# Projection stage: double-buffered query/key halves, value tile placed in the attention buffer, and the store-completion semaphore carried into the attention stage

A Trainium2 kernel in raw Bass, reviewed for correctness before it was run.

## The reference

~~~python
import numpy as np
import jax
import jax.numpy as jnp
def _softmax(x, axis=-1):
    return jax.nn.softmax(x, axis=axis)
def _gelu(x):
    return jax.nn.gelu(x, approximate=True)
def _silu(x):
    return jax.nn.silu(x)
def _sigmoid(x):
    return jax.nn.sigmoid(x)
def _layernorm(x, axis=-1, eps=1e-05):
    m = jnp.mean(x, axis=axis, keepdims=True)
    v = jnp.var(x, axis=axis, keepdims=True)
    return (x - m) / jnp.sqrt(v + eps)
def _scatter_add(tgt, idx, src, axis=0):
    return tgt.at[idx].add(src)
def _segment_sum(src, seg, n):
    return jax.ops.segment_sum(src, seg, n)
kernel_name = 'mk_seq_preln_d1_jaxref_r8_6cd500'
def setup_inputs(seed: int=0):
    np.random.seed(seed)
    _w = jnp.asarray
    def _L0_attn_setup():
        import jax, jax.numpy as jnp
        import numpy as np
        import math
        E = 256
        H = 16
        HD = E // H // 2
        DEPTH = 12
        LAMBDA_INIT = 0.8 - 0.6 * math.exp(-0.3 * DEPTH)
        key = jax.random.key(seed)
        ks = jax.random.split(key, 9)
        s = 0.02
        return {'x': jax.random.normal(ks[0], (2, 256, E), jnp.float32), 'Wq': jax.random.normal(ks[1], (E, E), jnp.float32) * s, 'Wk': jax.random.normal(ks[2], (E, E), jnp.float32) * s, 'Wv': jax.random.normal(ks[3], (E, E), jnp.float32) * s, 'Wo': jax.random.normal(ks[4], (E, E), jnp.float32) * s, 'lq1': jax.random.normal(ks[5], (HD,), jnp.float32) * 0.1, 'lk1': jax.random.normal(ks[6], (HD,), jnp.float32) * 0.1, 'lq2': jax.random.normal(ks[7], (HD,), jnp.float32) * 0.1, 'lk2': jax.random.normal(ks[8], (HD,), jnp.float32) * 0.1}
    _L0_attn_in = _L0_attn_setup()
    def _L0_ffn_setup():
        import jax, jax.numpy as jnp
        import numpy as np
        HIDDEN = 256
        MOE_INTER = 128
        SHARED_INTER = 512
        N_EXPERTS = 16
        TOP_K = 2
        N_GROUP = 4
        TOPK_GROUP = 2
        NORM_TOPK_PROB = True
        ROUTED_SCALING = 1.0
        def relu2(x):
            r = jax.nn.relu(x)
            return r * r
        def _get_topk_indices(scores, e_bias):
            T, E = scores.shape
            s = scores + e_bias[None, :]
            gsz = E // N_GROUP
            group_scores = jax.lax.top_k(s.reshape(T, N_GROUP, gsz), 2)[0].sum(-1)
            group_idx = jax.lax.top_k(group_scores, TOPK_GROUP)[1]
            group_mask = jnp.zeros((T, N_GROUP), dtype=bool).at[jnp.arange(T)[:, None], group_idx].set(True)
            score_mask = jnp.repeat(group_mask, gsz, axis=1)
            masked = jnp.where(score_mask, s, 0.0)
            topk_indices = jax.lax.top_k(masked, TOP_K)[1]
            return jax.lax.stop_gradient(topk_indices)
        def _router(x_flat, router_weight, e_bias):
            logits = jnp.einsum('th,eh->te', x_flat.astype(jnp.float32), router_weight.astype(jnp.float32))
            scores = jax.nn.sigmoid(logits)
            topk_indices = _get_topk_indices(scores, e_bias)
            topk_weights = jnp.take_along_axis(scores, topk_indices, axis=1)
            if NORM_TOPK_PROB:
                topk_weights = topk_weights / (topk_weights.sum(-1, keepdims=True) + 1e-20)
            return (topk_indices, topk_weights * ROUTED_SCALING)
        key = jax.random.key(seed)
        ks = jax.random.split(key, 6)
        s = 0.02
        hidden_states = jax.random.normal(ks[0], (1, 256, HIDDEN), dtype=jnp.float32)
        router_weight = jax.random.normal(ks[1], (N_EXPERTS, HIDDEN), dtype=jnp.float32) * s
        e_bias = jnp.zeros((N_EXPERTS,), dtype=jnp.float32)
        w_up = jax.random.normal(ks[2], (N_EXPERTS, HIDDEN, MOE_INTER), dtype=jnp.float32) * s
        w_down = jax.random.normal(ks[3], (N_EXPERTS, MOE_INTER, HIDDEN), dtype=jnp.float32) * s
        shared_up = jax.random.normal(ks[4], (HIDDEN, SHARED_INTER), dtype=jnp.float32) * s
        shared_down = jax.random.normal(ks[5], (SHARED_INTER, HIDDEN), dtype=jnp.float32) * s
        return {'hidden_states': hidden_states, 'router_weight': router_weight, 'e_bias': e_bias, 'w_up': w_up, 'w_down': w_down, 'shared_up': shared_up, 'shared_down': shared_down}
    _L0_ffn_in = _L0_ffn_setup()
    _d = {'L0_attn_x': _L0_attn_in['x'], 'L0_attn_Wq': _L0_attn_in['Wq'], 'L0_attn_Wk': _L0_attn_in['Wk'], 'L0_attn_Wv': _L0_attn_in['Wv'], 'L0_attn_Wo': _L0_attn_in['Wo'], 'L0_attn_lq1': _L0_attn_in['lq1'], 'L0_attn_lk1': _L0_attn_in['lk1'], 'L0_attn_lq2': _L0_attn_in['lq2'], 'L0_attn_lk2': _L0_attn_in['lk2'], 'L0_ffn_router_weight': _L0_ffn_in['router_weight'], 'L0_ffn_e_bias': _L0_ffn_in['e_bias'], 'L0_ffn_w_up': _L0_ffn_in['w_up'], 'L0_ffn_w_down': _L0_ffn_in['w_down'], 'L0_ffn_shared_up': _L0_ffn_in['shared_up'], 'L0_ffn_shared_down': _L0_ffn_in['shared_down']}
    _x0 = _d['L0_attn_x']
    _d['L0_attn_x'] = jax.random.normal(jax.random.fold_in(jax.random.key(seed), 1), (4, 512, 256), dtype=_x0.dtype)
    del _x0
    return _d
def reference(L0_attn_x, L0_attn_Wq, L0_attn_Wk, L0_attn_Wv, L0_attn_Wo, L0_attn_lq1, L0_attn_lk1, L0_attn_lq2, L0_attn_lk2, L0_ffn_router_weight, L0_ffn_e_bias, L0_ffn_w_up, L0_ffn_w_down, L0_ffn_shared_up, L0_ffn_shared_down):
    def _L0_attn_ref(x, Wq, Wk, Wv, Wo, lq1, lk1, lq2, lk2):
        import jax, jax.numpy as jnp
        import numpy as np
        import math
        E = 256
        H = 16
        HD = E // H // 2
        DEPTH = 12
        LAMBDA_INIT = 0.8 - 0.6 * math.exp(-0.3 * DEPTH)
        b, t, e = x.shape
        scaling = HD ** (-0.5)
        q = (x @ Wq).reshape(b, t, 2 * H, HD).transpose(0, 2, 1, 3) * scaling
        k = (x @ Wk).reshape(b, t, 2 * H, HD).transpose(0, 2, 1, 3)
        v = (x @ Wv).reshape(b, t, H, 2 * HD).transpose(0, 2, 1, 3)
        scores = jnp.einsum('bhqd,bhkd->bhqk', q, k)
        causal = jnp.triu(jnp.full((t, t), -jnp.inf, dtype=jnp.float32), 1)
        aw = jax.nn.softmax((scores + causal).astype(jnp.float32), axis=-1)
        lam = jnp.exp(jnp.sum(lq1 * lk1)) - jnp.exp(jnp.sum(lq2 * lk2)) + LAMBDA_INIT
        aw = aw.reshape(b, H, 2, t, t)
        aw = aw[:, :, 0] - lam * aw[:, :, 1]
        attn = jnp.einsum('bhqk,bhkd->bhqd', aw, v)
        attn = attn * jax.lax.rsqrt(jnp.mean(attn * attn, axis=-1, keepdims=True) + 1e-05)
        attn = attn * (1.0 - LAMBDA_INIT)
        attn = attn.transpose(0, 2, 1, 3).reshape(b, t, H * 2 * HD)
        return attn @ Wo
    def _L0_ffn_ref(hidden_states, router_weight, e_bias, w_up, w_down, shared_up, shared_down):
        import jax, jax.numpy as jnp
        import numpy as np
        HIDDEN = 256
        MOE_INTER = 128
        SHARED_INTER = 512
        N_EXPERTS = 16
        TOP_K = 2
        N_GROUP = 4
        TOPK_GROUP = 2
        NORM_TOPK_PROB = True
        ROUTED_SCALING = 1.0
        def relu2(x):
            r = jax.nn.relu(x)
            return r * r
        def _get_topk_indices(scores, e_bias):
            T, E = scores.shape
            s = scores + e_bias[None, :]
            gsz = E // N_GROUP
            group_scores = jax.lax.top_k(s.reshape(T, N_GROUP, gsz), 2)[0].sum(-1)
            group_idx = jax.lax.top_k(group_scores, TOPK_GROUP)[1]
            group_mask = jnp.zeros((T, N_GROUP), dtype=bool).at[jnp.arange(T)[:, None], group_idx].set(True)
            score_mask = jnp.repeat(group_mask, gsz, axis=1)
            masked = jnp.where(score_mask, s, 0.0)
            topk_indices = jax.lax.top_k(masked, TOP_K)[1]
            return jax.lax.stop_gradient(topk_indices)
        def _router(x_flat, router_weight, e_bias):
            logits = jnp.einsum('th,eh->te', x_flat.astype(jnp.float32), router_weight.astype(jnp.float32))
            scores = jax.nn.sigmoid(logits)
            topk_indices = _get_topk_indices(scores, e_bias)
            topk_weights = jnp.take_along_axis(scores, topk_indices, axis=1)
            if NORM_TOPK_PROB:
                topk_weights = topk_weights / (topk_weights.sum(-1, keepdims=True) + 1e-20)
            return (topk_indices, topk_weights * ROUTED_SCALING)
        orig_shape = hidden_states.shape
        x = hidden_states.reshape(-1, HIDDEN)
        T = x.shape[0]
        topk_indices, topk_weights = _router(x, router_weight, e_bias)
        combine = jnp.zeros((T, N_EXPERTS), dtype=topk_weights.dtype).at[jnp.arange(T)[:, None], topk_indices].add(topk_weights)
        h1 = jnp.einsum('th,ehi->tei', x, w_up)
        a = relu2(h1) * combine[:, :, None]
        routed = jnp.einsum('tei,eih->th', a, w_down)
        shared = relu2(hidden_states @ shared_up) @ shared_down
        return routed.reshape(orig_shape) + shared
    x = L0_attn_x
    x = x + _L0_attn_ref(_layernorm(x, axis=-1), L0_attn_Wq, L0_attn_Wk, L0_attn_Wv, L0_attn_Wo, L0_attn_lq1, L0_attn_lk1, L0_attn_lq2, L0_attn_lk2)
    x = x + _L0_ffn_ref(_layernorm(x, axis=-1), L0_ffn_router_weight, L0_ffn_e_bias, L0_ffn_w_up, L0_ffn_w_down, L0_ffn_shared_up, L0_ffn_shared_down)
    return x
_drawn_inputs = setup_inputs
def setup_inputs(seed=0):
    import zlib
    import numpy as np
    out = dict(_drawn_inputs(seed))
    spreads = {'L0_ffn_e_bias': (0.0, 0.332)}
    factors = {'L0_attn_lq1': 8.0,
     'L0_attn_lk1': 8.0,
     'L0_attn_lq2': 7.392,
     'L0_attn_lk2': 6.792,
     'L0_ffn_router_weight': 4.368,
     'L0_ffn_w_up': 3.076,
     'L0_ffn_w_down': 2.812}
    for name, (base, spread) in spreads.items():
        noise = np.random.default_rng([zlib.crc32(name.encode()), seed]).standard_normal(out[name].shape)
        drawn = base * np.exp(spread * noise) if base else spread * noise
        out[name] = jnp.asarray(drawn.astype(out[name].dtype))
    for name, factor in factors.items():
        out[name] = (out[name] * factor).astype(out[name].dtype)
    return out
~~~

## The kernel before

This version passed the check below.

Parts that the change does not touch are left out, as marked.

~~~python
import math
from contextlib import ExitStack
from collections import namedtuple
import concourse.bass as bass
from concourse import mybir
F32 = mybir.dt.float32
F32R = mybir.dt.float32r
BF16 = mybir.dt.bfloat16
ALU = mybir.AluOpType
ACT = mybir.ActivationFunctionType
AX = mybir.AxisListType
P = 128
LAMBDA_INIT = 0.8 - 0.6 * math.exp(-0.3 * 12)
EPS = 1e-5
GROUPS = 4
MASKED = -2.0e38
FAR = -1.0e30
class Shapes:
    pass
class Tensors:
    pass
def named(found):
    return namedtuple("Named", sorted(found))(**found)
def allocator(nc, stack, where, block=""):
    def tensor(name, shape, dt=F32):
        where[name] = stack.enter_context(nc.sbuf_tensor(block + name, list(shape), dt))
    def banks(name, n):
        where[name] = [stack.enter_context(nc.psum_tensor(f"{block}{name}{i}", [P, 512], F32))
                                for i in range(n)]
    def sems(names):
        for name in names.split():
            where[name] = stack.enter_context(nc.semaphore(block + name))
    return tensor, banks, sems
def chained(eng, semaphore, base=0):
    count = [0]
    def link(ins):
        count[0] += 1
        ins.then_inc(semaphore, 1)
        eng.wait_ge(semaphore, base + count[0])
    link.count = count
    return link
def stand(eng, passed):
    eng.sem_inc(passed, 1)
def matmul3(pe, o, w, m, start=True, stop=True):
    pe.matmul(o, w[0], m[1], start=start, stop=False)
    pe.matmul(o, w[1], m[0], start=False, stop=False)
    return pe.matmul(o, w[0], m[0], start=False, stop=stop)
def entries(buf, first, n):
    return buf[:, bass.ds(first, n), :]
def entry(buf, at):
    return entries(buf, at, 1).rearrange("p a s -> p (a s)")
def load_kq(sp, D, K, S, i, j):
# ... lines 53 to 63 left out
STEP_LOADS = 1 + 4
def project(nc, D, K, S):
    B, T, E, TB, KC, G, HD, VD, VW = D.B, D.T, D.E, D.TB, D.KC, D.G, D.HD, D.VD, D.VW
    made = {}
    with ExitStack() as st:
        tensor, banks, sems = allocator(nc, st, made, "project_")
        tensor("w_raw", [P, 4, KC, E])
        tensor("w_h", [P, 3, KC, E], F32R)
        tensor("w_l", [P, 3, KC, E], F32R)
        tensor("x", [P, B * TB, E])
        tensor("xn", [P, TB, E])
        tensor("stats", [P, TB, 6])
        tensor("mv", [P, TB, 2])
        tensor("std", [P, TB])
        tensor("rstd", [P, TB])
        made["xT_h"], made["part_h"] = K.ffn_h[:, 0:KC, :], K.ffn_h[:, KC:KC + 4, :]
        made["xT_l"], made["part_l"] = K.ffn_l[:, 0:KC, :], K.ffn_l[:, KC:KC + 4, :]
        tensor("v", [P, G, TB, 2, VW])
        tensor("lam_in", [P, 4, HD])
        tensor("lam_pr", [P, 2, HD])
        tensor("lam_sum", [P, 2])
        tensor("lam_exp", [P, 2])
        banks("ps_t", KC)
        banks("ps_qk", 4)
        banks("ps_v", 2)
        w_loaded = [st.enter_context(nc.semaphore(f"w_loaded{n}")) for n in range(4)]
        x_loaded = [st.enter_context(nc.semaphore(f"x_loaded{n}")) for n in range(TB + B - 1)]
        sems("passed lam_loaded eps_set ident_set ones_set masks_set rings_set w_high w_low dve_step var_ready "
             "std_ready xn_ready xT_turned xTh_ready xTl_ready qk_done v_done ph_ready pl_ready "
             "v_copied parts_stored lam_dot lam_exped")
        M = named(made)
        LN_STEPS = 2 * TB
        STORED = (4 * KC + 1) * 16
        block = st.enter_context(nc.Block())
        @block.sync
        def _(sp):
            def store_parts(b, first=False):
                sp.wait_ge(M.ph_ready, 4 * b + 4)
                sp.wait_ge(M.pl_ready, 4 * b + 4 + 4)
                for m in range(KC):
                    steps = bass.ds(b * G + m * (G // KC), G // KC)
                    for dst, part, low in ((S.q, m, 2), (S.k, KC + m, 1)):
                        sp.dma_start(dst[steps, :, :, low].rearrange("g s r t -> (g s r) t").bitcast(F32),
                                     M.part_l[:, part, :].bitcast(F32)).then_inc(M.parts_stored, 16)
                        places = slice(0, 2) if low == 2 else slice(0, 3, 2)
                        sp.dma_start(dst[steps, :, :, places].rearrange("g s r c t -> (g s r) c t").bitcast(F32),
                                     M.part_h[:, part, :].bitcast(F32).unsqueeze(1).to_broadcast([P, 2, T])
                                     ).then_inc(M.parts_stored, 16)
                sp.wait_ge(M.v_copied, TB * b + TB + 4)
                sp.dma_start(S.v[bass.ds(b * G, G)].rearrange("g p w -> p g w"),
                             M.v[:, :].rearrange("p g t h w -> p g (t h w)")).then_inc(M.parts_stored, 16)
            for b in range(B):
                for t in range(TB) if b == 0 else (None,):
                    tiles = slice(t, t + 1) if b == 0 else slice(b * TB, (b + 1) * TB)
                    sp.dma_start(M.x[:, tiles], S.x.rearrange("b (t p) e -> p (b t) e", p=P)[:, tiles]
                                 ).then_inc(x_loaded[t if b == 0 else TB - 1 + b], 16)
            store_parts(0)
            store_parts(1)
            sp.wait_ge(M.rings_set, 2)
            for j in range(D.RING):
                load_kq(sp, D, K, S, j, j)
                if j < D.RING - 1:
                    load_v(sp, K, S, j, j)
            store_parts(2)
            store_parts(3)
            sp.wait_ge(M.parts_stored, STORED * B + 16)
        @block.scalar
        def _(act):
            for n, w in enumerate((S.wq, S.wk, S.wv, S.wo)):
                act.dma_start(M.w_raw[:, n], w.rearrange("(c p) n -> p c n", p=P)).then_inc(w_loaded[n], 16)
            for n, v in enumerate((S.lq1, S.lk1, S.lq2, S.lk2)):
                act.dma_start(M.lam_in[:, n, :], v.partition_broadcast(P)).then_inc(M.lam_loaded, 16)
            act.wait_ge(M.eps_set, 1)
            def high(n):
                act.wait_ge(w_loaded[n], 16)
                act.copy(M.w_h[:, n] if n < 3 else K.wo_h[:, :, :], M.w_raw[:, n]).then_inc(M.w_high, 1)
            def spread(b):
                act.wait_ge(M.var_ready, b + 1)
                act.activation(M.std[:, :], M.mv[:, :, 1], ACT.Sqrt, bias=K.eps_col[:, 0:1]
                               ).then_inc(M.std_ready, 1)
            def turned_high(b):
                act.wait_ge(M.xT_turned, b + 2)
                act.wait_ge(M.v_done, b + 1)
                for c in range(KC):
                    act.copy(M.xT_h[:, c, :], M.ps_t[c][:, :]).then_inc(M.xTh_ready, 1)
            def parts_high(b):
                act.wait_ge(M.parts_stored, STORED * b + 16)
                for c in range(4):
                    act.wait_ge(M.qk_done, 4 * b + c + 1)
                    act.activation(M.part_h[:, c, :], M.ps_qk[c][:, :], ACT.Copy,
                                   scale=D.SCALE if c < KC else 1.0).then_inc(M.ph_ready, 1)
            def values(b):
                act.wait_ge(M.v_done, b + 2)
                for t in range(TB):
                    act.copy(M.v[:, :, t, :, 0:VD],
                             M.ps_v[t // 2][:, (t % 2) * E:(t % 2 + 1) * E].rearrange(
                                 "p (g h d) -> p g h d", g=G, d=VD)).then_inc(M.v_copied, 1)
            spread(0)
            for n in range(4):
                high(n)
            act.wait_ge(M.ones_set, 1)
            turned_high(0)
            with act.Fori(0, B - 1) as b:
                spread(b + 1)
                parts_high(b)
                turned_high(b + 1)
                values(b)
            parts_high(B - 1)
            values(B - 1)
            act.wait_ge(M.lam_dot, 1)
            act.activation(M.lam_exp[:, :], M.lam_sum[:, :], ACT.Exp).then_inc(M.lam_exped, 1)
        @block.gpsimd
        def _(pool):
            pool.sem_inc(M.parts_stored, 16)
            pool.sem_inc(M.v_copied, 4)
            pool.sem_inc(M.v_done, 1)
            pool.sem_inc(M.xT_turned, 1)
            pool.sem_inc(M.xTl_ready, KC)
            pool.sem_inc(M.pl_ready, 4)
            pool.memset(K.eps_col[:, :], EPS).then_inc(M.eps_set, 1)
            pool.memset(K.ident[:, :], 1.0).then_inc(M.ident_set, 1)
            pool.wait_ge(M.ident_set, 1)
            pool.affine_select(out=K.ident[:, :], in_=K.ident[:, :], pattern=[[-1, P]],
                               compare_op=ALU.is_equal, fill=0.0, base=0,
                               channel_multiplier=1).then_inc(M.ident_set, 1)
            def low(n):
                high_half = M.w_h[:, n] if n < 3 else K.wo_h[:, :, :]
                low_half = M.w_l[:, n] if n < 3 else K.wo_l[:, :, :]
                pool.wait_ge(M.w_high, n + 1)
                pool.tensor_tensor(low_half, M.w_raw[:, n], high_half.bitcast(F32),
                                   ALU.subtract).then_inc(M.w_low, 1)
            for n in range(3):
                low(n)
            pool.memset(M.v[:, :], 1.0).then_inc(M.ones_set, 1)
            pool.memset(K.zeros_b[:, :], 0.0).then_inc(M.masks_set, 1)
            pool.memset(K.mask_b[:, :, :], MASKED).then_inc(M.masks_set, 1)
            pool.memset(K.ident_b[:, :], 1.0).then_inc(M.masks_set, 1)
            pool.wait_ge(M.masks_set, 3)
            pool.affine_select(out=K.mask_b[:, :, :], in_=K.mask_b[:, :, :], pattern=[[0, 4], [1, P]],
                               compare_op=ALU.is_gt, fill=0.0, base=0,
                               channel_multiplier=-1).then_inc(M.masks_set, 1)
            pool.affine_select(out=K.ident_b[:, :], in_=K.ident_b[:, :], pattern=[[-1, P]],
                               compare_op=ALU.is_equal, fill=0.0, base=0,
                               channel_multiplier=1).then_inc(M.masks_set, 1)
            pool.memset(K.k_ring[:, :, :].bitcast(F32), 1.0).then_inc(M.rings_set, 1)
            pool.memset(K.q_ring[:, :, :, :].bitcast(F32), 0.0).then_inc(M.rings_set, 1)
            low(3)
        @block.vector
        def _(dve):
            def x_tile(b, t):
                return entry(M.x, b * TB + t)
            def norm(b):
                for t in range(TB):
                    if isinstance(b, int) and b == 0:
                        dve.wait_ge(x_loaded[t], 16)
                    dve.bn_stats(M.stats[:, t, :], x_tile(b, t)).then_inc(M.dve_step, 1)
                dve.wait_ge(M.dve_step, LN_STEPS * b + TB)
                stand(dve, M.passed)
                for t in range(TB):
                    dve.bn_aggr(M.mv[:, t, :], M.stats[:, t, :]).then_inc(
                        M.var_ready if t == TB - 1 else M.dve_step, 1)
                dve.wait_ge(M.std_ready, b + 1)
                dve.reciprocal(M.rstd[:, :], M.std[:, :]).then_inc(M.dve_step, 1)
                dve.wait_ge(M.dve_step, LN_STEPS * b + 2 * TB)
                dve.wait_ge(M.xT_turned, b + 1)
                for t in range(TB):
                    dve.tensor_scalar(M.xn[:, t, :], x_tile(b, t), M.mv[:, t, 0:1],
                                      M.rstd[:, t:t + 1], ALU.subtract, ALU.mult).then_inc(M.xn_ready, 1)
            def turned_low(b):
                for c in range(KC):
                    dve.wait_ge(M.xTh_ready, KC * b + c + 1)
                    dve.tensor_tensor(M.xT_l[:, c, :], M.ps_t[c][:, :], M.xT_h[:, c, :].bitcast(F32),
                                      ALU.subtract).then_inc(M.xTl_ready, 1)
            def parts_low(b):
                for c in range(4):
                    dve.wait_ge(M.ph_ready, 4 * b + c + 1)
                    dve.scalar_tensor_tensor(M.part_l[:, c, :], M.ps_qk[c][:, :],
                                             D.SCALE if c < KC else 1.0,
                                             M.part_h[:, c, :].bitcast(F32), ALU.mult,
                                             ALU.subtract).then_inc(M.pl_ready, 1)
            norm(0)
            for b in range(1, B):
                dve.wait_ge(x_loaded[TB - 1 + b], 16)
            turned_low(0)
            with dve.Fori(0, B - 1) as b:
                norm(b + 1)
                parts_low(b)
                turned_low(b + 1)
            parts_low(B - 1)
            link = chained(dve, M.dve_step, LN_STEPS * B)
            dve.wait_ge(M.lam_loaded, 64)
            pairs = M.lam_in[:, :, :].rearrange("p (a two) d -> p a two d", two=2)
            link(dve.tensor_tensor(M.lam_pr[:, :, :], pairs[:, :, 0, :], pairs[:, :, 1, :], ALU.mult))
            dve.tensor_reduce(M.lam_sum[:, :], M.lam_pr[:, :, :], AX.X, ALU.add).then_inc(M.lam_dot, 1)
            dve.wait_ge(M.lam_exped, 1)
            link(dve.tensor_tensor(K.neg_lam[:, :], M.lam_exp[:, 1:2], M.lam_exp[:, 0:1], ALU.subtract))
            link(dve.tensor_scalar(K.neg_lam[:, :], K.neg_lam[:, :], -LAMBDA_INIT, None, ALU.add))
        @block.tensor
        def _(pe):
            pe.wait_ge(M.ident_set, 2)
            def turn(b):
                pe.wait_ge(M.xTl_ready, KC * b + KC)
# ... lines 266 to 271 left out
            def queries_keys(b):
                pe.wait_ge(M.xTl_ready, KC * b + 2 * KC)
                pe.wait_ge(M.pl_ready, 4 * b + 4)
                for part in range(4):
                    n, m = part // KC, part % KC
                    if m == 0:
                        pe.wait_ge(M.w_low, n + 1)
                    for c in range(KC):
                        ins = matmul3(pe, M.ps_qk[part][:, :],
                                      [w[:, n, c, m * P:(m + 1) * P] for w in (M.w_h, M.w_l)],
                                      [x[:, c, :] for x in (M.xT_h, M.xT_l)],
                                      start=c == 0, stop=c == KC - 1)
                    ins.then_inc(M.qk_done, 1)
            def values(b):
                pe.wait_ge(M.w_low, 3)
                pe.wait_ge(M.v_copied, 4 * b + 4)
                for t in range(TB):
                    for c in range(KC):
                        ins = matmul3(pe, M.ps_v[t // 2][:, (t % 2) * E:(t % 2 + 1) * E],
                                      [x[:, c, t * P:(t + 1) * P] for x in (M.xT_h, M.xT_l)],
                                      [w[:, 2, c, :] for w in (M.w_h, M.w_l)],
                                      start=c == 0, stop=c == KC - 1)
# ... lines 294 to 301 left out
def attend(nc, D, K, S):
    T, TB, VD, VW, SH, ROWS, HD, STEPS = D.T, D.TB, D.VD, D.VW, D.SH, D.ROWS, D.HD, D.STEPS
    RING, E, KC, NS, NX = D.RING, D.E, D.KC, D.NS, D.NX
    ROUNDS = STEPS // RING
    made = {}
    with ExitStack() as st:
        tensor, banks, sems = allocator(nc, st, made, "attend_")
        tensor("weights", [P, 2, 2 * E])
        tensor("m_rows", [2 * SH, RING, T], F32R)
        tensor("probs", [P, 5, 2, 512])
        tensor("pv_copy", [P, T])
        tensor("sums_pv", [P, 2, TB, SH, VW])
        tensor("recip", [P, 2, TB, 2, 2])
        tensor("first", [P, TB, 2, VD])
# ... lines 316 to 318 left out
        made["ps_s"] = st.enter_context(nc.psum_tensor("ps_s", [P, 2, 2, 512], F32))
# ... lines 320 to 322 left out
        weights_loaded = [st.enter_context(nc.semaphore(f"weights_loaded{j}")) for j in range(2)]
        m_loaded = [st.enter_context(nc.semaphore(f"m_loaded{j}")) for j in range(RING)]
        sems("passed pv_zeroed s_filled exp_done max_filled max_read max_step max_halves m_turned "
             "m_copied weights_high weights_low cut_done pv_stage pv_copied out_turned acc_stored recip_step recip_ready parts_ready mixed")
        M = named(made)
# ... lines 328 to 333 left out
        CHUNKS = 5
        WEIGHT_ROUNDS = NX // RING
        FILLS = [(3, [s]) for s in range(SH)] + [(2, [s]) for s in range(SH)] + [(1, [0, 1]), (1, [2, 3])] \
            + [(0, list(range(SH)))]
        NF = len(FILLS)
        block = st.enter_context(nc.Block())
        @block.sync
        def _(sp):
            def load_weights(n, j):
                sp.wait_ge(M.weights_low, n + 1)
                up, down = M.weights[:, j % 2, 0:E], M.weights[:, j % 2, E:2 * E]
                if isinstance(n, int):
                    sources = S.shared_up[:, n * P:(n + 1) * P], S.shared_down[n * P:(n + 1) * P, :]
                else:
                    e = bass.ds(n - NS, 1)
                    sources = (S.w_up[e].rearrange("o a i -> (o a) i"), S.w_down[e].rearrange("o i e -> (o i) e"))
                sp.dma_start(up.rearrange("p (c i) -> p c i", c=KC), sources[0].rearrange("(c p) i -> p c i", p=P)
                             ).then_inc(weights_loaded[j % 2], 16)
                sp.dma_start(down, sources[1]).then_inc(weights_loaded[j % 2], 16)
            def load_max(i, j):
                sp.wait_ge(M.m_copied, i + 1)
                for s in range(SH):
                    sp.dma_start(K.q_ring[3 * ROWS:3 * ROWS + 2, j, s, :].bitcast(F32),
                                 M.m_rows[s::SH, j, :].bitcast(F32)).then_inc(m_loaded[j], 16)
            load_max(0, 0)
            def step(i, j, last=False, weights=True):
                if not (last and j > 0):
                    sp.wait_ge(M.pv_stage, 3 * i + 3)
                    load_v(sp, K, S, i + RING - 1, (j - 1) % RING)
                if not (last and j == RING - 1):
                    load_max(i + 1, (j + 1) % RING)
                if weights:
                    load_weights(i, j)
                if not last:
                    sp.wait_ge(M.s_filled, CHUNKS * i + CHUNKS)
                    load_kq(sp, D, K, S, i + RING, j)
            for j in range(RING):
                step(j, j)
            with sp.Fori(1, WEIGHT_ROUNDS) as r:
                for j in range(RING):
                    step(r * RING + j, j)
            with sp.Fori(WEIGHT_ROUNDS, ROUNDS - 1) as r:
                for j in range(RING):
                    step(r * RING + j, j, weights=False)
            for j in range(RING):
                step(STEPS - RING + j, j, last=True, weights=False)
        @block.gpsimd
        def _(pool):
            pool.sem_inc(M.weights_low, 2)
            def split_low(n, j):
                at = entry(K.ffn_h, n), entry(K.ffn_l, n)
                pool.wait_ge(M.weights_high, n + 1)
                pool.tensor_tensor(at[1], M.weights[:, j % 2, :], at[0].bitcast(F32), ALU.subtract
# ... lines 387 to 390 left out
            def mix(i, j):
# ... lines 392 to 394 left out
                for n, o in enumerate((M.first, M.second)):
                    pool.tensor_tensor(o[:, :, :, :], pv[:, :, :, n, 0:VD],
                                       M.recip[:, j % 2, :, :, n].unsqueeze(3).to_broadcast([P, TB, 2, VD]),
                                       ALU.mult).then_inc(M.parts_ready, 1)
                pool.wait_ge(M.parts_ready, 2 * i + 2)
                pool.tensor_tensor(entry(K.attn, i), M.first[:, :, :, :].rearrange("p t h d -> p (t h d)"),
                                   M.second[:, :, :, :].rearrange("p t h d -> p (t h d)"), ALU.add
                                   ).then_inc(M.mixed, 1)
            def step(i, j, first=False, weights=True):
                pool.wait_ge(M.exp_done, CHUNKS * i + 2 + 2)
                stand(pool, M.passed)
                cut(M.probs[:, 0:2].rearrange("p u n q -> p (u n) q")[:, :, 0:P])
                pool.wait_ge(M.exp_done, CHUNKS * i + 4 + 2)
                stand(pool, M.passed)
                tiles = M.probs[:, 2:4].rearrange("p u n q -> p (u n) q")
                cut(tiles[:, :, 0:P])
                cut(tiles[:, :, T - P:T])
                pool.wait_ge(M.exp_done, CHUNKS * i + 5 + 2)
                stand(pool, M.passed)
                halves = M.probs[:, 4].rearrange("p n (a q) -> p (n a) q", a=2)
                cut(halves[:, :, 0:P])
# ... lines 416 to 424 left out
            with pool.Fori(WEIGHT_ROUNDS, ROUNDS) as r:
                for j in range(RING):
                    step(r * RING + j, j, weights=False)
            mix(STEPS - 1, RING - 1)
        @block.scalar
        def _(act):
            act.sem_inc(M.exp_done, 2)
            act.sem_inc(M.pv_copied, 1)
            act.sem_inc(M.out_turned, 1)
# ... lines 434 to 445 left out
            def split_high(n, j):
                turn = n // 2 if isinstance(n, int) else r_turns[0] * (RING // 2) + j // 2
                act.wait_ge(weights_loaded[j % 2], 32 * (turn + 1))
                act.copy(entry(K.ffn_h, n), M.weights[:, j % 2, :]).then_inc(M.weights_high, 1)
            def step(i, j, first=False, last=False, weights=True):
                exp(i, 0, (CHUNKS * j) % 2)
                if not first:
# ... lines 453 to 475 left out
        def _(dve):
            dve.sem_inc(M.max_read, 2)
            dve.sem_inc(M.acc_stored, 2)
            dve.sem_inc(M.mixed, 2)
            def reduce(i, j, f, first=False):
                tile, heads = FILLS[f]
                if f == 0 and not first:
                    dve.wait_ge(M.max_halves, i)
                dve.wait_ge(M.max_filled, NF * i + f + 1)
                dve.tensor_reduce(M.neg_max[:, tile, heads[0]:heads[-1] + 1],
                                  M.ps_m[(NF * j + f) % 2][:, 0:len(heads) * (tile + 1) * P]
                                  .rearrange("p (s k) -> p s k", s=len(heads)),
                                  AX.X, ALU.max, negate=True).then_inc(M.max_read, 1)
            def halves(i, first=False):
                dve.wait_ge(M.max_read, NF * i + NF + 2)
                if not first:
# ... lines 492 to 497 left out
            def store(i, j):
# ... lines 499 to 509 left out
                odd = r.rearrange("p t h two -> p (t h) two")[:, :, 1]
                dve.tensor_scalar(odd, odd, K.neg_lam[:, 0:1], None, ALU.mult).then_inc(M.recip_ready, 1)
            def step(i, j, first=False, last=False):
                ahead = not (last and j >= RING - 2)
                for f in range(NF):
# ... lines 515 to 533 left out
        def _(pe):
# ... lines 535 to 548 left out
            def maxima(i, j, f):
# ... lines 550 to 558 left out
                pe.matmul(diagonal[:, :, n_k - P:n_k], K.ident_b[:, :], K.mask_b[:, 0:len(heads), :],
                          start=False, stop=True).then_inc(M.max_filled, 1)
            def turn_max(i):
                pe.wait_ge(M.max_halves, i + 1)
# ... lines 563 to 582 left out
            def turn_out(i):
# ... lines 584 to 587 left out
                ins.then_inc(M.out_turned, 1)
            def step(i, j, first=False, last=False):
                ahead = not (last and j >= RING - 2)
                if ahead:
# ... lines 592 to 643 left out
def experts(nc, D, K, S):
    B, T, E, TB, KC, G, VD, NE, NX, NS = D.B, D.T, D.E, D.TB, D.KC, D.G, D.VD, D.NE, D.NX, D.NS
    H = G * 2 * TB
    GS = NE // GROUPS
    made = {}
    with ExitStack() as st:
# ... lines 650 to 692 left out
        weight_loaded = [st.enter_context(nc.semaphore(f"weight_loaded{j}")) for j in range(4)]
# ... lines 694 to 698 left out
        M = named(made)
# ... lines 700 to 708 left out
        def _(sp):
# ... lines 710 to 730 left out
            store_comb(0)
            def batch(b, first=False, last=False):
                for e in range(NE):
                    load_weight(b, e)
# ... lines 735 to 747 left out
        def _(pool):
# ... lines 749 to 757 left out
            def square(b):
                heads = entries(K.attn, b * G, G).rearrange("p g (x d) -> p (g x) d", d=VD)
                pool.tensor_tensor(M.square[:, :, :], heads, heads, ALU.mult).then_inc(M.squared, 1)
            def weigh(b, n):
                e = n - NS
# ... lines 763 to 766 left out
                pool.tensor_tensor(M.act[:, n % 2, :], M.relu[:, n % 2, :], M.weight[:, e % 4, :],
                                   ALU.mult).then_inc(M.weighted, 1)
            square(0)
            pool.memset(M.rw_h[:, :, :].bitcast(F32), 0.0).then_inc(M.rw_zeroed, 1)
            pool.memset(M.rw_l[:, :, :].bitcast(F32), 0.0).then_inc(M.rw_zeroed, 1)
            for e in range(NE):
                pool.memset(M.order[:, e:e + 1], float(NE - e)).then_inc(M.order_set, 1)
            def batch(b, last=False):
                for n in range(NX):
                    if n == 0 and not last:
# ... lines 777 to 784 left out
        def _(act):
# ... lines 786 to 797 left out
            def spread(b):
                act.wait_ge(M.var_ready, b + 1)
                act.activation(M.std[:, :], M.mv[:, :, 1], ACT.Sqrt, bias=K.eps_col[:, 0:1]
                               ).then_inc(M.std_ready, 1)
            def rows_high(b):
                act.wait_ge(M.rows_turned, b + 2)
                for c in range(KC):
                    act.copy(M.xT_h[:, c, bass.ds(half(b), T)], M.ps_t[c][:, :]).then_inc(M.xTh_ready, 1)
            def copy_logits(b):
                act.wait_ge(M.logits_done, b + 1)
# ... lines 808 to 816 left out
            def relu(b, n):
# ... lines 818 to 820 left out
                act.activation(M.relu[:, n % 2, :], M.ps_h[n % 2][:, :], ACT.Relu).then_inc(M.relu_done, 1)
            def high(b, n):
                k = NX * b + n
                act.wait_ge(M.act_done, k + 1 + 2)
# ... lines 825 to 844 left out
            high(0, 0)
            def batch(b, last=False):
                for n in range(NX):
                    later(relu, b, n + 2, last)
# ... lines 849 to 869 left out
        def _(dve):
            ROUTER_STEPS = 35
            STEPS = 4 + 2 * TB + ROUTER_STEPS
# ... lines 873 to 875 left out
            def norm_heads(b):
# ... lines 877 to 883 left out
                for t in range(TB):
                    dve.tensor_tensor(M.normed[:, t, :].rearrange("p (g h d) -> p g h d", g=G, d=VD),
                                      heads[:, :, t], scale[:, :, t].unsqueeze(3).to_broadcast([P, G, 2, VD]),
                                      ALU.mult).then_inc(M.heads_normed, 1)
            def heads_low(b):
                for c in range(KC):
# ... lines 890 to 892 left out
            def add_rows(b):
# ... lines 894 to 896 left out
                for pair in range(2):
                    rows = entries(M.x_sb, b * TB + 2 * pair, 2).rearrange("p t e -> p (t e)")
                    dve.tensor_tensor(rows, rows, M.ps_x[pair][:, :], ALU.add).then_inc(M.dve_step, 1)
                dve.wait_ge(M.dve_step, base + 2)
                stand(dve, M.passed)
                for t in range(TB):
                    dve.bn_stats(M.stats[:, t, :], entry(M.x_sb, b * TB + t)).then_inc(M.dve_step, 1)
                dve.wait_ge(M.dve_step, base + 2 + TB)
                stand(dve, M.passed)
                for t in range(TB):
                    dve.bn_aggr(M.mv[:, t, :], M.stats[:, t, :]).then_inc(
                        M.var_ready if t == TB - 1 else M.dve_step, 1)
            def norm_rows(b):
                dve.wait_ge(M.std_ready, b + 1)
                dve.reciprocal(M.rstd[:, :], M.std[:, :]).then_inc(M.dve_step, 1)
                dve.wait_ge(M.dve_step, STEPS * b + 4 + 2 * TB)
                dve.wait_ge(M.heads_turned, b + 1)
                for t in range(TB):
                    dve.tensor_scalar(M.normed[:, t, :], entry(M.x_sb, b * TB + t), M.mv[:, t, 0:1],
                                      M.rstd[:, t:t + 1], ALU.subtract, ALU.mult).then_inc(M.rows_normed, 1)
            def rows_low(b):
                for c in range(KC):
# ... lines 919 to 934 left out
            def top_other(link, vals, n, hot, both):
                top(link, vals, n, hot)
                link(dve.tensor_tensor(both, both, hot, ALU.add))
            def route(b, part):
                done = [0, 6, 12, 19, 25, 31][part]
                link = chained(dve, M.dve_step, STEPS * b + 4 + 2 * TB + done)
# ... lines 941 to 1013 left out
            low(0, 0)
            def batch(b, first=False, last=False):
                for n in range(NX):
                    later(low, b, n + 1, last)
# ... lines 1018 to 1043 left out
        def _(pe):
# ... lines 1045 to 1048 left out
            def turn_rows(b):
                pe.wait_ge(M.rows_normed, TB * b + TB)
                turn(M.rows_turned)
            def turn(semaphore):
                for c in range(KC):
                    for t in range(TB):
                        ins = pe.transpose(M.ps_t[c][:, t * P:(t + 1) * P],
                                           M.normed[:, t, c * P:(c + 1) * P], K.ident[:, :])
                ins.then_inc(semaphore, 1)
            def project_heads(b):
                pe.wait_ge(M.aTl_ready, KC * b + KC)
# ... lines 1060 to 1067 left out
            def logits(b):
                pe.wait_ge(M.xTl_ready, KC * b + KC)
                pe.wait_ge(M.var_ready, b + 1)
                for c in range(KC):
                    ins = matmul3(pe, M.ps_x[0][:, :], [w[:, c, :] for w in (M.rw_h, M.rw_l)],
# ... lines 1073 to 1094 left out
            def down(b, n):
# ... lines 1096 to 1098 left out
                for c in range(KC):
                    ins = matmul3(pe, M.ps_o[c][:, :],
                                  [w[:, n, E + c * P:E + (c + 1) * P] for w in (K.ffn_h, K.ffn_l)],
                                  [a[:, n % 2, :] for a in (M.act_h, M.act_l)],
                                  start=n == 0, stop=n == NX - 1)
# ... lines 1104 to 1125 left out
            turn_comb(0)
            def batch(b, first=False, last=False):
                for n in range(NX):
                    later(up, b, n + 2, last)
# ... lines 1130 to 1151 left out
def layer_kernel(nc, x, wq, wk, wv, wo, lq1, lk1, lq2, lk2, router_w, e_bias, w_up, w_down,
                 shared_up, shared_down, out):
    D, S = Shapes(), Tensors()
    kept = {}
    D.B, D.T, D.E = x.shape
    D.HD = lq1.shape[0]
    D.VD = 2 * D.HD
    D.VW = D.VD + 1
    D.KC = D.E // P
    D.TB = D.T // P
    D.SH = 4
    D.ROWS = D.SH * D.HD
    D.G = D.E // D.ROWS
    D.STEPS = D.B * D.G
    D.NE = router_w.shape[0]
    D.NS = shared_up.shape[1] // P
    D.NX = D.NS + D.NE
    D.SCALE = D.HD ** -0.5
    assert D.KC == 2 and D.TB == 4 and D.ROWS == 32 and w_up.shape[2] == P and D.STEPS % 4 == 0 and D.NS == 4 and D.B == 4
    S.x, S.wq, S.wk, S.wv, S.wo, S.lq1, S.lk1, S.lq2, S.lk2 = x, wq, wk, wv, wo, lq1, lk1, lq2, lk2
    S.router_w, S.e_bias, S.w_up, S.w_down = router_w, e_bias, w_up, w_down
    S.shared_up, S.shared_down, S.out = shared_up, shared_down, out
    D.RING = 4
    S.q = nc.dram_tensor("q_halves", [D.STEPS, D.SH, D.HD, 3, D.T], F32R, kind="Internal").ap()
    S.k = nc.dram_tensor("k_halves", [D.STEPS, D.SH, D.HD, 3, D.T], F32R, kind="Internal").ap()
    S.v = nc.dram_tensor("values", [D.STEPS, P, D.TB * 2 * D.VW], F32, kind="Internal").ap()
    S.comb = nc.dram_tensor("comb_rows", [D.NE, D.B * D.T], F32, kind="Internal").ap()
    with ExitStack() as ctx:
        tensor, _, _ = allocator(nc, ctx, kept)
        tensor("attn", [P, D.STEPS, D.TB * 2 * D.VD])
        tensor("ident", [P, P])
        tensor("wo_h", [P, D.KC, D.E], F32R)
        tensor("wo_l", [P, D.KC, D.E], F32R)
        tensor("ffn_h", [P, D.NX, 2 * D.E], F32R)
        tensor("ffn_l", [P, D.NX, 2 * D.E], F32R)
        tensor("eps_col", [P, 1])
        tensor("neg_lam", [P, 1])
        with ExitStack() as attention:
            tensor, _, _ = allocator(nc, attention, kept)
            tensor("k_ring", [P, D.RING, D.T], F32R)
            tensor("q_ring", [P, D.RING, D.SH, D.T], F32R)
            tensor("v_ring", [P, D.RING, D.TB, 2, D.VW])
            tensor("ident_b", [P, P], BF16)
            tensor("mask_b", [P, D.SH, P], BF16)
            tensor("zeros_b", [P, D.T], BF16)
            for name in ("kq_loaded", "v_loaded"):
                kept[name] = [attention.enter_context(nc.semaphore(f"{name}{j}")) for j in range(D.RING)]
            K = named(kept)
            project(nc, D, K, S)
            attend(nc, D, K, S)
        experts(nc, D, K, S)
_INS = ['L0_attn_x', 'L0_attn_Wq', 'L0_attn_Wk', 'L0_attn_Wv', 'L0_attn_Wo', 'L0_attn_lq1', 'L0_attn_lk1',
        'L0_attn_lq2', 'L0_attn_lk2', 'L0_ffn_router_weight', 'L0_ffn_e_bias', 'L0_ffn_w_up',
        'L0_ffn_w_down', 'L0_ffn_shared_up', 'L0_ffn_shared_down']
def kernel(**inputs):
    import numpy as _np
    import concourse.bacc as _bacc
    from concourse import mybir as _mybir
    from concourse.bass_utils import run_bass_kernel_spmd as _run
    nc = _bacc.Bacc("TRN2", target_bir_lowering=False, num_devices=1)
    arrays, args = {}, []
    for name in _INS:
        a = _np.ascontiguousarray(inputs[name])
        arrays[f"in_{name}_dram"] = a
        args.append(nc.dram_tensor(f"in_{name}_dram", a.shape, _mybir.dt.from_np(a.dtype), kind="ExternalInput").ap())
    shape = inputs['L0_attn_x'].shape
    out = nc.dram_tensor("out_0_dram", shape, _mybir.dt.float32, kind="ExternalOutput").ap()
# ... lines 1219 to 1222 left out
~~~

## The change

The projection stage should no longer wait for one batch's stores before producing the next batch's query and key halves. `part_h` and `part_l` therefore get two sets of four entries, chosen by `b % 2`, and `parts_stored` starts with one extra batch of credit. The value tile moves into `K.attn` and the semaphore into the outer scope, so the last stores can drain after the projection block ends; the attention stage waits for them before its first load. Smaller moves load the Sqrt table early, cast the first three weights before the statistics are needed, and set the ones columns first.

~~~diff
--- before.py
+++ after.py
@@ -75,11 +75,13 @@
         tensor("stats", [P, TB, 6])
         tensor("mv", [P, TB, 2])
         tensor("std", [P, TB])
         tensor("rstd", [P, TB])
-        made["xT_h"], made["part_h"] = K.ffn_h[:, 0:KC, :], K.ffn_h[:, KC:KC + 4, :]
-        made["xT_l"], made["part_l"] = K.ffn_l[:, 0:KC, :], K.ffn_l[:, KC:KC + 4, :]
-        tensor("v", [P, G, TB, 2, VW])
+        made["xT_h"], made["xT_l"] = K.ffn_h[:, 0:KC, :], K.ffn_l[:, 0:KC, :]
+        made["part_h"], made["part_l"] = K.ffn_h[:, KC:KC + 8, :], K.ffn_l[:, KC:KC + 8, :]
+        made["v"] = K.attn[:, :, :].rearrange("p n e -> p (n e)")[
+            :, 0:G * TB * 2 * VW].rearrange("p (g t h w) -> p g t h w", g=G, t=TB, w=VW)
+        tensor("table", [P, 1])
         tensor("lam_in", [P, 4, HD])
         tensor("lam_pr", [P, 2, HD])
         tensor("lam_sum", [P, 2])
         tensor("lam_exp", [P, 2])
@@ -87,47 +89,47 @@
         banks("ps_qk", 4)
         banks("ps_v", 2)
         w_loaded = [st.enter_context(nc.semaphore(f"w_loaded{n}")) for n in range(4)]
         x_loaded = [st.enter_context(nc.semaphore(f"x_loaded{n}")) for n in range(TB + B - 1)]
-        sems("passed lam_loaded eps_set ident_set ones_set masks_set rings_set w_high w_low dve_step var_ready "
+        sems("passed lam_loaded eps_set ident_set ones_set masks_set rings_set w_high w_low table_in dve_step var_ready "
              "std_ready xn_ready xT_turned xTh_ready xTl_ready qk_done v_done ph_ready pl_ready "
-             "v_copied parts_stored lam_dot lam_exped")
+             "v_copied lam_dot lam_exped")
         M = named(made)
         LN_STEPS = 2 * TB
-        STORED = (4 * KC + 1) * 16
+        STORED = D.STORED
         block = st.enter_context(nc.Block())
         @block.sync
         def _(sp):
-            def store_parts(b, first=False):
+            def store_parts(b):
                 sp.wait_ge(M.ph_ready, 4 * b + 4)
                 sp.wait_ge(M.pl_ready, 4 * b + 4 + 4)
                 for m in range(KC):
                     steps = bass.ds(b * G + m * (G // KC), G // KC)
                     for dst, part, low in ((S.q, m, 2), (S.k, KC + m, 1)):
                         sp.dma_start(dst[steps, :, :, low].rearrange("g s r t -> (g s r) t").bitcast(F32),
-                                     M.part_l[:, part, :].bitcast(F32)).then_inc(M.parts_stored, 16)
+                                     M.part_l[:, 4 * (b % 2) + part, :].bitcast(F32)).then_inc(K.parts_stored, 16)
                         places = slice(0, 2) if low == 2 else slice(0, 3, 2)
                         sp.dma_start(dst[steps, :, :, places].rearrange("g s r c t -> (g s r) c t").bitcast(F32),
-                                     M.part_h[:, part, :].bitcast(F32).unsqueeze(1).to_broadcast([P, 2, T])
-                                     ).then_inc(M.parts_stored, 16)
+                                     M.part_h[:, 4 * (b % 2) + part, :].bitcast(F32).unsqueeze(1).to_broadcast([P, 2, T])
+                                     ).then_inc(K.parts_stored, 16)
                 sp.wait_ge(M.v_copied, TB * b + TB + 4)
                 sp.dma_start(S.v[bass.ds(b * G, G)].rearrange("g p w -> p g w"),
-                             M.v[:, :].rearrange("p g t h w -> p g (t h w)")).then_inc(M.parts_stored, 16)
+                             M.v.rearrange("p g t h w -> p g (t h w)")).then_inc(K.parts_stored, 16)
             for b in range(B):
                 for t in range(TB) if b == 0 else (None,):
                     tiles = slice(t, t + 1) if b == 0 else slice(b * TB, (b + 1) * TB)
                     sp.dma_start(M.x[:, tiles], S.x.rearrange("b (t p) e -> p (b t) e", p=P)[:, tiles]
                                  ).then_inc(x_loaded[t if b == 0 else TB - 1 + b], 16)
             store_parts(0)
             store_parts(1)
             sp.wait_ge(M.rings_set, 2)
+            sp.wait_ge(K.parts_stored, 2 * STORED + 16)
             for j in range(D.RING):
                 load_kq(sp, D, K, S, j, j)
                 if j < D.RING - 1:
                     load_v(sp, K, S, j, j)
             store_parts(2)
             store_parts(3)
-            sp.wait_ge(M.parts_stored, STORED * B + 16)
         @block.scalar
         def _(act):
             for n, w in enumerate((S.wq, S.wk, S.wv, S.wo)):
                 act.dma_start(M.w_raw[:, n], w.rearrange("(c p) n -> p c n", p=P)).then_inc(w_loaded[n], 16)
@@ -146,24 +148,27 @@
                 act.wait_ge(M.v_done, b + 1)
                 for c in range(KC):
                     act.copy(M.xT_h[:, c, :], M.ps_t[c][:, :]).then_inc(M.xTh_ready, 1)
             def parts_high(b):
-                act.wait_ge(M.parts_stored, STORED * b + 16)
+                act.wait_ge(K.parts_stored, STORED * b + 16)
                 for c in range(4):
                     act.wait_ge(M.qk_done, 4 * b + c + 1)
-                    act.activation(M.part_h[:, c, :], M.ps_qk[c][:, :], ACT.Copy,
+                    act.activation(entry(M.part_h, 4 * (b % 2) + c), M.ps_qk[c][:, :], ACT.Copy,
                                    scale=D.SCALE if c < KC else 1.0).then_inc(M.ph_ready, 1)
             def values(b):
                 act.wait_ge(M.v_done, b + 2)
+                act.wait_ge(K.parts_stored, STORED * (b + 1) + 16)
                 for t in range(TB):
                     act.copy(M.v[:, :, t, :, 0:VD],
                              M.ps_v[t // 2][:, (t % 2) * E:(t % 2 + 1) * E].rearrange(
                                  "p (g h d) -> p g h d", g=G, d=VD)).then_inc(M.v_copied, 1)
+            act.activation(M.table[:, :], K.eps_col[:, :], ACT.Sqrt).then_inc(M.table_in, 1)
+            for n in range(3):
+                high(n)
             spread(0)
-            for n in range(4):
-                high(n)
             act.wait_ge(M.ones_set, 1)
             turned_high(0)
+            high(3)
             with act.Fori(0, B - 1) as b:
                 spread(b + 1)
                 parts_high(b)
                 turned_high(b + 1)
@@ -173,9 +178,9 @@
             act.wait_ge(M.lam_dot, 1)
             act.activation(M.lam_exp[:, :], M.lam_sum[:, :], ACT.Exp).then_inc(M.lam_exped, 1)
         @block.gpsimd
         def _(pool):
-            pool.sem_inc(M.parts_stored, 16)
+            pool.sem_inc(K.parts_stored, STORED + 16)
             pool.sem_inc(M.v_copied, 4)
             pool.sem_inc(M.v_done, 1)
             pool.sem_inc(M.xT_turned, 1)
             pool.sem_inc(M.xTl_ready, KC)
@@ -191,11 +196,11 @@
                 low_half = M.w_l[:, n] if n < 3 else K.wo_l[:, :, :]
                 pool.wait_ge(M.w_high, n + 1)
                 pool.tensor_tensor(low_half, M.w_raw[:, n], high_half.bitcast(F32),
                                    ALU.subtract).then_inc(M.w_low, 1)
+            pool.memset(M.v, 1.0).then_inc(M.ones_set, 1)
             for n in range(3):
                 low(n)
-            pool.memset(M.v[:, :], 1.0).then_inc(M.ones_set, 1)
             pool.memset(K.zeros_b[:, :], 0.0).then_inc(M.masks_set, 1)
             pool.memset(K.mask_b[:, :, :], MASKED).then_inc(M.masks_set, 1)
             pool.memset(K.ident_b[:, :], 1.0).then_inc(M.masks_set, 1)
             pool.wait_ge(M.masks_set, 3)
@@ -236,11 +241,11 @@
                                       ALU.subtract).then_inc(M.xTl_ready, 1)
             def parts_low(b):
                 for c in range(4):
                     dve.wait_ge(M.ph_ready, 4 * b + c + 1)
-                    dve.scalar_tensor_tensor(M.part_l[:, c, :], M.ps_qk[c][:, :],
+                    dve.scalar_tensor_tensor(entry(M.part_l, 4 * (b % 2) + c), M.ps_qk[c][:, :],
                                              D.SCALE if c < KC else 1.0,
-                                             M.part_h[:, c, :].bitcast(F32), ALU.mult,
+                                             entry(M.part_h, 4 * (b % 2) + c).bitcast(F32), ALU.mult,
                                              ALU.subtract).then_inc(M.pl_ready, 1)
             norm(0)
             for b in range(1, B):
                 dve.wait_ge(x_loaded[TB - 1 + b], 16)
@@ -354,8 +359,9 @@
                 sp.wait_ge(M.m_copied, i + 1)
                 for s in range(SH):
                     sp.dma_start(K.q_ring[3 * ROWS:3 * ROWS + 2, j, s, :].bitcast(F32),
                                  M.m_rows[s::SH, j, :].bitcast(F32)).then_inc(m_loaded[j], 16)
+            sp.wait_ge(K.parts_stored, D.STORED * (D.B + 1) + 16)
             load_max(0, 0)
             def step(i, j, last=False, weights=True):
                 if not (last and j > 0):
                     sp.wait_ge(M.pv_stage, 3 * i + 3)
@@ -1170,8 +1176,9 @@
     assert D.KC == 2 and D.TB == 4 and D.ROWS == 32 and w_up.shape[2] == P and D.STEPS % 4 == 0 and D.NS == 4 and D.B == 4
     S.x, S.wq, S.wk, S.wv, S.wo, S.lq1, S.lk1, S.lq2, S.lk2 = x, wq, wk, wv, wo, lq1, lk1, lq2, lk2
     S.router_w, S.e_bias, S.w_up, S.w_down = router_w, e_bias, w_up, w_down
     S.shared_up, S.shared_down, S.out = shared_up, shared_down, out
+    D.STORED = (4 * D.KC + 1) * 16
     D.RING = 4
     S.q = nc.dram_tensor("q_halves", [D.STEPS, D.SH, D.HD, 3, D.T], F32R, kind="Internal").ap()
     S.k = nc.dram_tensor("k_halves", [D.STEPS, D.SH, D.HD, 3, D.T], F32R, kind="Internal").ap()
     S.v = nc.dram_tensor("values", [D.STEPS, P, D.TB * 2 * D.VW], F32, kind="Internal").ap()
@@ -1193,8 +1200,9 @@
             tensor("v_ring", [P, D.RING, D.TB, 2, D.VW])
             tensor("ident_b", [P, P], BF16)
             tensor("mask_b", [P, D.SH, P], BF16)
             tensor("zeros_b", [P, D.T], BF16)
+            kept["parts_stored"] = attention.enter_context(nc.semaphore("parts_stored"))
             for name in ("kq_loaded", "v_loaded"):
                 kept[name] = [attention.enter_context(nc.semaphore(f"{name}{j}")) for j in range(D.RING)]
             K = named(kept)
             project(nc, D, K, S)
~~~

## The check

The check is the build for the chip, then a run in the instruction-level simulator with its race detector on. The run must end, and the outputs must be finite and agree with the reference within bounds. The ways it can end:

A. it passes
B. a data race: two accesses to the same memory (SBUF, PSUM or DRAM) that nothing orders, a PSUM bank conflict among them
C. a semaphore race: a wait that different increments can meet, or an increment or clear that is not ordered with a wait and can change what the wait sees
D. deadlock or hang: instructions wait on each other for ever, whether the build finds the cycle, the simulator stops, or the run times out
E. NaN or inf turns up in an output or on the way
F. wrong values: finite, but they differ from the reference by more than the check allows
G. a read of memory that was never written or still holds another tile's data, or an access out of bounds
H. the build refuses the kernel: no space, an operand or instruction that the hardware rules do not allow, or a check of the builder such as low-precision accumulation
I. the chip stops the program with an error

## The review, before the run

**Store semaphore (highest risk).** `STORED` = (4·2+1)·16 = 144, and the pool starts `K.parts_stored` at 144+16 = 160. Full totals are 304 after batch 0, 448 after batch 1, 592 after batch 2 and 736 after batch 3.

- `parts_high(b)` waits for 144b+16: 16, 160, 304, 448. The first two are met by the pool's credit alone.
- `values(b)` waits for 144(b+1)+16: 160, 304, 448, 592.
- `sp` waits for 304 before `load_kq`, and for 736 in `attend`.

The value 304 is meant to say "batch 0 is stored". That holds only if no batch 1 store can count towards it.

Before the change, `parts_high(1)` waited for all of batch 0. `store_parts(1)` waits for `ph_ready` >= 8, so it could not issue earlier. Every wait was then for the full count of everything in flight.

Now `parts_high(1)` waits for 160, which is already there. The eight query and key stores of `store_parts(1)` need only `ph_ready` >= 8, `pl_ready` >= 12 and the issue of batch 0's value store. Nothing waits for batch 0 to finish.

When ScalarE reaches `values(1)`, 9 stores of batch 0 and 8 of batch 1 may be in flight. That is 272 possible increments, of which the wait needs any 144. The Trainium skill, "DMA: Bandwidth & Descriptors", says that completion is not FIFO per issuing engine and that two in-flight DMAs sharing a semaphore can fill each other's count. Being on one `sp` queue does not rescue the wait.

Three users rely on it:
- `values(1)` overwrites `M.v`, which batch 0's last store reads.
- `parts_high(2)` and, through `ph_ready`, `parts_low(2)` overwrite half 0.
- `sp` loads steps 0–3 from DRAM that batch 0's stores wrote.

The pattern repeats at 448 and 592. Elsewhere the kernel gives each group of in-flight loads its own semaphore (`x_loaded`, `w_loaded`, `m_loaded[j]`, `kq_loaded`), which is the discipline missing here. One semaphore per batch parity, each waited to its full count, would restore it.

**Final wait.** 736 is the full total, so it is exact. It precedes `load_max(0, 0)` and every `load_weights`. Writes to `ffn_h` follow `weights_loaded`. `mix` writes `K.attn` only after the score chain that needs those loaded maxima. Both are ordered after the drain.

**Aliases.** `attn` holds 32·128 = 4096 floats per partition and `v` needs 8·4·2·17 = 1088. `part_h` spans entries 2–9 of 20, and `xT` keeps 0–1. There is no overlap and no freed tensor under a late DMA.

**Ones columns.** `pool.memset(M.v, 1.0)` precedes `ones_set`. ScalarE waits for that before any value copy, and copies leave column 16 alone.

**Dynamic index.** `4 * (b % 2) + c` is at most 7 of 8 entries. `entry(...)` with a register index followed by `bitcast` is already used on `ffn_h`. A remainder of a loop register is the one build doubt.

**Deadlock.** `values(1)` needs batch 0's value store, which needs `v_copied` >= 8 from `values(0)`. `parts_high(3)` needs only batches 0 and 1. `sp` waits on `rings_set`, which the pool sets before `low(3)`. There is no cycle.

**Weight order.** `high(3)` now follows `turned_high(0)`; `low(3)` waits for `w_high` >= 4 and comes last on the pool. PE waits only for `w_low` up to 3.

**Table warm-up.** The Sqrt activation reads `eps_col` after `eps_set`; its output is unused.

**PSUM and numerics.** Bank hand-offs (`pl_ready`, `v_copied`, `xTl_ready`) are untouched, and the arithmetic is the same.

Least trust: the 304 waits on `K.parts_stored`, first met at `values(1)`. A semaphore check should object to the wait itself. A memory check could instead report the overwrite of `M.v`.

A 12%, B 9%, C 70%, D 2%, E 1%, F 1%, G 1%, H 3%, I 1%.

Forecast: C.

## The result

The version failed with a semaphore race.

~~~text
SemaphoreRace: Activation (I-247) waits for semaphore $100 parts_stored >= 304, which can be met by SP (I-61) (incremented it to 176), SP (I-62) (incremented it to 192), SP (I-63) (incremented it to 208), SP (I-64) (incremented it to 224), SP (I-65) (incremented it to 240), SP (I-66) (incremented it to 256), SP (I-67) (incremented it to 272), SP (I-68) (incremented it to 288), SP (I-70) (incremented it to 304) and also by SP (I-67) (incremented it to 272), SP (I-68) (incremented it to 288), SP (I-70) (incremented it to 304), SP (I-73) (incremented it to 320), SP (I-74) (incremented it to 336), SP (I-75) (incremented it to 352), SP (I-76) (incremented it to 368), SP (I-77) (incremented it to 384), SP (I-78) (incremented it to 400): on hardware the wait may pass after either.
~~~

## The repair

A later version passed the same check. Against the failing version:

~~~diff
--- before.py
+++ after.py
@@ -94,18 +94,19 @@
              "std_ready xn_ready xT_turned xTh_ready xTl_ready qk_done v_done ph_ready pl_ready "
              "v_copied lam_dot lam_exped")
         M = named(made)
         LN_STEPS = 2 * TB
         STORED = D.STORED
         block = st.enter_context(nc.Block())
         @block.sync
         def _(sp):
             def store_parts(b):
+                sp.wait_ge(K.parts_stored, STORED * (b + 1) + 16)
                 sp.wait_ge(M.ph_ready, 4 * b + 4)
                 sp.wait_ge(M.pl_ready, 4 * b + 4 + 4)
                 for m in range(KC):
                     steps = bass.ds(b * G + m * (G // KC), G // KC)
                     for dst, part, low in ((S.q, m, 2), (S.k, KC + m, 1)):
                         sp.dma_start(dst[steps, :, :, low].rearrange("g s r t -> (g s r) t").bitcast(F32),
                                      M.part_l[:, 4 * (b % 2) + part, :].bitcast(F32)).then_inc(K.parts_stored, 16)
                         places = slice(0, 2) if low == 2 else slice(0, 3, 2)
                         sp.dma_start(dst[steps, :, :, places].rearrange("g s r c t -> (g s r) c t").bitcast(F32),
@@ -116,19 +117,18 @@
                              M.v.rearrange("p g t h w -> p g (t h w)")).then_inc(K.parts_stored, 16)
             for b in range(B):
                 for t in range(TB) if b == 0 else (None,):
                     tiles = slice(t, t + 1) if b == 0 else slice(b * TB, (b + 1) * TB)
                     sp.dma_start(M.x[:, tiles], S.x.rearrange("b (t p) e -> p (b t) e", p=P)[:, tiles]
                                  ).then_inc(x_loaded[t if b == 0 else TB - 1 + b], 16)
             store_parts(0)
             store_parts(1)
             sp.wait_ge(M.rings_set, 2)
-            sp.wait_ge(K.parts_stored, 2 * STORED + 16)
             for j in range(D.RING):
                 load_kq(sp, D, K, S, j, j)
                 if j < D.RING - 1:
                     load_v(sp, K, S, j, j)
             store_parts(2)
             store_parts(3)
         @block.scalar
         def _(act):
             for n, w in enumerate((S.wq, S.wk, S.wv, S.wo)):
~~~

## Which parts matter

Each of these was run through the same check:

- only the part of the repair at lines 103 to 103 (from `sp.wait_ge(M.ph_ready, 4 * b + 4)`) of the failing version: passed the check
- only the part of the repair at lines 125 to 125 (from `sp.wait_ge(K.parts_stored, 2 * STORED + 16)`) of the failing version: failed with a semaphore race, as before

## Why

**The count.** The pool starts the semaphore with `pool.sem_inc(K.parts_stored, STORED + 16)`, which is 144 + 16 = 160. Each batch then adds nine stores of 16, so batch 0 ends at 304 and batch 1 at 448. On ScalarE, `values(1)` runs `act.wait_ge(K.parts_stored, STORED * (b + 1) + 16)`, which asks for 304. `parts_high(2)` asks for 304 again. Both take 304 to mean that batch 0 is stored.

**Why 304 is ambiguous.** With the extra 144 of credit, `parts_high(1)` needs only 160, and that is present before any store has landed. It fills the second half of `part_h`, and `ph_ready` reaches 8. `store_parts(1)` then waits for `ph_ready` and `pl_ready` but for no store of batch 0 to land, so it issues its eight query and key stores. When ScalarE reaches its wait for 304, up to 17 stores can be outstanding, and any nine of them supply the missing 144.

**The tool's two sets.** The first set is I-61 to I-68 and I-70. These are nine stores, and the one-number gap fits the `v_copied` wait before the value store. The second set is I-67, I-68, I-70 and I-73 to I-78, which is three stores of batch 0 and six of batch 1. The gap from I-70 to I-73 fits the two waits that open `store_parts(1)`. Nine times 16 is 144 in both sets. In the second set the first six stores of batch 0 have not landed.

**Before the change.** `parts_high(1)` waited for all of batch 0, so `ph_ready` could not reach 8, and `store_parts(1)` could not issue, until batch 0 had landed. That wait on ScalarE kept the batches apart on the shared semaphore. The added credit removed it and put nothing in its place on `sp`.

**The repair.** The added line in `store_parts`, `sp.wait_ge(K.parts_stored, STORED * (b + 1) + 16)`, holds the issuer at 160, 304, 448 and 592. No store of a batch is issued until the previous batch has landed. Each wait value then has only one set of increments that can reach it. The line run alone passed. It is a cure, because it enforces the order that the other waits assume. Computing the query and key halves of batch b+1 may still overlap the stores of batch b; the stores of different batches no longer overlap.

Deleting `sp.wait_ge(K.parts_stored, 2 * STORED + 16)` does not remove the fault: run alone, it failed as before. With the new line in place that wait is redundant, since `store_parts(1)` has already waited for 304 before the first `load_kq`.

**Not settled.** The message does not say which source line is I-247. `values(1)` is the first wait for 304 on any engine: `parts_high(2)` follows it on ScalarE, and the `sp` wait follows `store_parts(1)`, which needs `v_copied` >= 12 from `values(1)`. No run shows whether the `sp` wait, or the waits at 448 and 592, would be reported in their turn. The time cost of the repair is not shown either.

## On a chip

It could do harm on a chip. The Trainium skill's "DMA: Bandwidth & Descriptors" says that DMA completion is not FIFO per issuing engine, and reports stale data on trn2 when two DMAs in flight shared one semaphore. By the code, an early pass at 304 would let ScalarE overwrite `M.v` or half 0 of `part_h`, or let `sp` load steps 0–3, while batch 0's stores are still moving; no run on a chip is shown.

## The review in hindsight

The forecast was right. The deciding step was to ask whether 304 could be reached without all of batch 0: "When ScalarE reaches `values(1)`, 9 stores of batch 0 and 8 of batch 1 may be in flight. That is 272 possible increments, of which the wait needs any 144." It got there by following the credit of 160 into `parts_high(1)`, and by comparing with the earlier version, where that wait held batch 1 back.

It also placed the first bad wait at `values(1)`, which agrees with an Activation wait in the message, and it did not accept the single `sp` queue as an order on completion.

Its proposed cure, one semaphore per batch parity, is not run. The repair that passed keeps one semaphore and makes the issuer wait before each batch. It adds one wait, deletes one that became redundant, and leaves the other wait values as they were.

## What to carry to other kernels

When a change adds credit to a semaphore so that a producer may run ahead, check whether the removed wait was also what kept two groups of DMAs from being in flight on that semaphore together. For each wait, add to the starting count every increment that could land before the waited value is reached; if the sum exceeds that value, the value does not say which transfers have landed. Two ways to keep the groups apart are to make the issuer wait for the full count of one group before it starts the next, as the repair here does, or to follow the skill page's advice of one semaphore per in-flight slot; recount every wait after either.
